# A change to a kernel

A Trainium2 kernel in raw Bass. Each change is traced through the code before it is run; then its result is given, and at the end why.

## The inputs

From the reference program:

~~~python
kernel_name = 'mk_seq_postln_d2_jaxref_r8_2a2c57'
~~~

The reference program's inputs, by name, type and shape:

~~~text
L0_attn_hidden_size: float32 [4, 256, 512]
L0_attn_Wq_c: float32 [192, 512]
L0_attn_bq_c: float32 [192]
L0_attn_Wq_up: float32 [6144, 192]
L0_attn_bq_up: float32 [6144]
L0_attn_Wkv_c: float32 [128, 512]
L0_attn_bkv_c: float32 [128]
L0_attn_Wkv_up: float32 [8192, 64]
L0_attn_bkv_up: float32 [8192]
L0_attn_Wo: float32 [512, 128]
L0_attn_bo: float32 [512]
L0_ffn_gate_wq: int32 [1376, 512]
L0_ffn_up_wq: int32 [1376, 512]
L0_ffn_down_wq: int32 [512, 1376]
L0_ffn_gate_scale: float32 [1376]
L0_ffn_up_scale: float32 [1376]
L0_ffn_down_scale: float32 [512]
L1_attn_wq: float32 [512, 6144]
L1_attn_wkv: float32 [512, 8256]
L1_attn_wo: float32 [4096, 512]
L1_ffn_W: float32 [512, 512]
L1_ffn_b: float32 [512]
L1_ffn_Wq: float32 [256, 512]
L1_ffn_Wk: float32 [256, 512]
L1_ffn_A: float32 [8, 16, 512]
L1_ffn_Bm: float32 [8, 512, 16]
~~~

## The kernel

This version passes the check below. Parts that the changes do not touch are left out, as marked.

~~~python
from contextlib import ExitStack
import numpy as np
import concourse.bass as bass
from concourse import mybir
F32 = mybir.dt.float32
F32R = mybir.dt.float32r
I32 = mybir.dt.int32
ALU = mybir.AluOpType
ACT = mybir.ActivationFunctionType
AX = mybir.AxisListType.X
P = 128
NB, S, HID = 4, 256, 512
T = NB * S
NT = T // P
KC = HID // P
HALF = 512
EPS = 1e-5
NH = 32
QL, KVL, NOPE, ROPE, VH = 192, 64, 128, 64, 128
SCALE0 = float(NOPE + ROPE) ** -0.5
W0 = 2 * P + KVL + 2 * ROPE + 2
INTER = 1376
EXACT = 256
NI = -(-INTER // P)
DN, DR, DV = 128, 64, 128
# ... lines 26 to 29 left out
def f32(ap):
    return ap.bitcast(F32)
def need(eng, sem, value):
    if isinstance(value, int) and value <= 0:
        return
    eng.wait_ge(sem, value)
# ... lines 36 to 41 left out
def has(x, n):
    return not isinstance(x, int) or 0 <= x < n
def matmul3(pe, out, w, x, start, stop):
    pe.matmul(out, w[0], x[0], start=start, stop=False, skip_group_check=True)
    pe.matmul(out, w[0], x[1], start=False, stop=False, skip_group_check=True)
    return pe.matmul(out, w[1], x[0], start=False, stop=stop, skip_group_check=True)
class Kit:
    def __init__(self, nc, ctx, tag):
        self.nc, self.ctx, self.tag = nc, ctx, tag
    def sb(self, name, shape, dt=F32):
        return self.ctx.enter_context(self.nc.sbuf_tensor(f"{self.tag}_{name}", shape, dt))
    def ps(self, name):
        return self.ctx.enter_context(self.nc.psum_tensor(f"{self.tag}_{name}", [P, 512], F32))
    def sem(self, name):
        return self.ctx.enter_context(self.nc.semaphore(f"{self.tag}_{name}"))
def build(nc, io):
    with ExitStack() as ctx:
        k = Kit(nc, ctx, "g")
        g = {
            "res": k.sb("res", [P, NT, HID]),
            "xT": (k.sb("xT_hi", [P, KC, T], F32R), k.sb("xT_lo", [P, KC, T], F32R)),
# ... lines 63 to 69 left out
            "tick": k.sem("tick"),
            "ln": {n: k.sem(n) for n in ("st", "mv", "add", "rs", "xn", "t", "hi", "lo")},
# ... lines 72 to 75 left out
        def kit(tag, memory):
            new = Kit(nc, memory, tag)
            new.sem = Kit(nc, sems, tag).sem
            return new
        norm0, norm1, norm2 = (Norm(g, n) for n in range(3))
        accs = ctx.enter_context(ExitStack())
# ... lines 82 to 89 stand in the diff
            with ExitStack() as m:
                ffn0 = FFN0(nc, kit("f", m), io, g)
                with ExitStack() as m2:
                    attention0_out(nc, kit("o", m2), g, acc, norm0, ffn0)
                accs.close()
                ffn0.run(norm0, norm1, attn1)
            with ExitStack() as m:
# ... lines 97 to 103 stand in the diff
    qb = k.sb("qb", [P, T], F32R)
    kv = (k.sb("kv_hi", [P, T], F32R), k.sb("kv_lo", [P, T], F32R))
    cs = k.sb("cs", [P, NT, P], F32R)
    with ExitStack() as ctx:
        t = Kit(nc, ctx, "p")
        xraw = t.sb("xraw", [P, KC, T])
        wraw = t.sb("wraw", [P, KC, 3 * P])
        whi = t.sb("whi", [P, KC, 3 * P], F32R)
        wlo = t.sb("wlo", [P, KC, 3 * P], F32R)
        kvraw = t.sb("kvraw", [P, T])
        bias = t.sb("bias", [P, 3])
        zero = t.sb("zero", [P, P])
# ... lines 116 to 136 stand in the diff
                sp.dma_start(g["wo"][:, :], io["wo0"]).then_inc(s_bv, 16)
            @block.gpsimd
            def _(pool):
# ... lines 140 to 145 left out
                pool.wait_ge(s_bo, 16)
                pool.wait_ge(s_res, 16)
                for j in range(NT):
# ... lines 149 to 159 stand in the diff
                    act.wait_ge(s_mm, i + 1)
                    if m == 2:
                        act.activation(kvraw[:, tok], banks[i % 2][:, :], ACT.Identity,
                                       bias=bias[:, m:m + 1]).then_inc(s_raw, 1)
                        act.wait_ge(s_raw, n + 1)
                        act.activation(kv[0][:, tok], kvraw[:, tok], ACT.Identity).then_inc(s_hi, 1)
                    else:
                        out = qa[0] if m == 0 else qb
                        act.activation(out[:, tok], banks[i % 2][:, :], ACT.Identity,
                                       bias=bias[:, m:m + 1]).then_inc(s_hi, 1)
                for n in range(2):
                    act.wait_ge(s_tr, n + 1)
                    src = banks[2 + n][:, :].rearrange("p (t l) -> p t l", l=P)
# ... lines 173 to 183 stand in the diff
                    dve.wait_ge(s_hi, i + 1)
                    if m == 2:
                        dve.tensor_tensor(kv[1][:, tok], kvraw[:, tok], f32(kv[0][:, tok]),
                                          ALU.subtract).then_inc(s_lo, 1)
                    else:
                        r = slice(0, P) if m == 0 else slice(QL - P, P)
                        hi, lo = (qa[0], qa[1]) if m == 0 else (qb, qb)
                        dve.scalar_tensor_tensor(out=lo[r, tok], in0=banks[i % 2][r, :], scalar=bias[r, m:m + 1],
                                                 in1=f32(hi[r, tok]), op0=ALU.add, op1=ALU.subtract).then_inc(s_lo, 1)
                for n in range(2):
                    dve.wait_ge(s_chi, n + 1)
                    src = banks[2 + n][:, :].rearrange("p (t l) -> p t l", l=P)
                    dve.tensor_tensor(cs[:, 4 * n:4 * n + 4, KVL:P], src[:, :, 0:KVL],
                                      f32(cs[:, 4 * n:4 * n + 4, 0:KVL]), ALU.subtract).then_inc(s_clo, 1)
                dve.wait_ge(s_bv, 32)
# ... lines 199 to 211 stand in the diff
                pe.wait_ge(s_id, 3)
                pe.wait_ge(s_raw, 2)
                for n in range(2):
# ... lines 215 to 217 left out
                    mm.then_inc(s_tr, 1)
                for acc in accs:
                    for j in range(4):
# ... lines 221 to 237 stand in the diff
        wvs = (t.sb("wv_hi", [P, VH], F32R), t.sb("wv_lo", [P, VH], F32R))
        gm = t.sb("gm", [P, 2, P])
        gms = (t.sb("gm_hi", [P, 2, P], F32R), t.sb("gm_lo", [P, 2, P], F32R))
        gb = t.sb("gb", [P, 1])
        q = [(t.sb(f"q{i}_hi", [P, HALF], F32R), t.sb(f"q{i}_lo", [P, HALF], F32R)) for i in range(2)]
        o = [(t.sb(f"o{i}_hi", [P, HALF], F32R), t.sb(f"o{i}_lo", [P, HALF], F32R)) for i in range(2)]
        pr = [t.sb(f"pr{i}", [P, 2, S]) for i in range(NB)]
        pt = [(t.sb(f"pt{i}_hi", [P, 2, S], F32R), t.sb(f"pt{i}_lo", [P, 2, S], F32R)) for i in range(NB)]
        nmax = [t.sb(f"nmax{i}", [P, 2]) for i in range(NB)]
        rsum = [t.sb(f"rsum{i}", [P, 2]) for i in range(NB)]
        rinv = [t.sb(f"rinv{i}", [P, 2]) for i in range(NB)]
        bq = t.ps("bq")
# ... lines 250 to 256 stand in the diff
        s_tmm, s_thi, s_tlo = k.sem("t_mm"), k.sem("t_hi"), k.sem("t_lo")
        s_pv, s_ohi, s_olo = k.sem("pv"), k.sem("o_hi"), k.sem("o_lo")
        s_wvh, s_wvl, s_om = k.sem("wv_hi"), k.sem("wv_lo"), k.sem("om")
# ... lines 260 to 270 left out
        with nc.Block() as block:
            @block.sync
            def _(sp):
# ... lines 274 to 281 stand in the diff
                      .then_inc(s_wv, 16)
                def fetch_part(h):
                    need(sp, s_mag, h)
                    sp.dma_start(part[:, :], parts[bass.ds(h, 1), :, :].rearrange("a p n -> (a p) n"))\
                      .then_inc(s_part, 16)
                def both(h):
# ... lines 288 to 294 stand in the diff
            @block.gpsimd
            def _(pool):
                def rope_part(h):
                    pool.wait_ge(s_w, 16 * h + 16)
                    need(pool, s_glo, h)
                    need(pool, s_qlo, 2 * h)
                    plain(pool, s_tick)
                    pool.tensor_scalar(gm[:, :, KVL:P], rope, SCALE0, None, ALU.mult)
                    pool.tensor_scalar(gb[:, :], bcols[:, 1:2], SCALE0, None, ALU.mult).then_inc(s_gpool, 1)
                def split_wv(h):
                    pool.wait_ge(s_wv, 16 * h + 16)
                    need(pool, s_om, 2 * h)
                    plain(pool, s_tick)
                    pool.tensor_copy(wvs[0][:, :], wv[:, :]).then_inc(s_wvh, 1)
                    pool.wait_ge(s_wvh, h + 1)
                    pool.tensor_tensor(wvs[1][:, :], wv[:, :], f32(wvs[0][:, :]), ALU.subtract).then_inc(s_wvl, 1)
# ... lines 311 to 326 left out
            def _(act):
                def merged(h):
                    act.wait_ge(s_graw, h + 1)
                    act.wait_ge(s_gpool, h + 1)
                    act.activation(gms[0][:, :, :], gm[:, :, :], ACT.Identity).then_inc(s_ghi, 1)
                def query(p, par):
                    act.wait_ge(s_qmm, p + 1)
                    act.activation(q[par][0][:, :], bq[:, :], ACT.Identity, bias=gb[:, :]).then_inc(s_qhi, 1)
                def exps(s, b):
                    act.wait_ge(s_max, s + 1)
                    for i in range(2):
                        m = act.activation(pr[b][:, i, :], bs[b % 2][:, i * S:(i + 1) * S], ACT.Exp,
                                           bias=nmax[b][:, i:i + 1], accum_out=rsum[b][:, i:i + 1])
                    m.then_inc(s_exp, 1)
                def probs(s, b):
                    act.wait_ge(s_tmm, s + 1)
                    act.activation(pt[b][0][:, :, :], bt[b % 2][:, :].rearrange("p (a n) -> p a n", a=2),
                                   ACT.Identity).then_inc(s_thi, 1)
                def outs(p, par):
                    act.wait_ge(s_pv, 2 * p + 2)
                    act.activation(o[par][0][:, :], bo[:, :], ACT.Identity).then_inc(s_ohi, 1)
# ... lines 348 to 366 left out
            def _(dve):
# ... lines 368 to 383 left out
                def maxes(s, b):
                    dve.wait_ge(s_smm, s + 1)
                    dve.tensor_reduce(nmax[b][:, :], bs[b % 2][:, :].rearrange("p (a n) -> p a n", a=2), AX,
                                      ALU.max, negate=True).then_inc(s_max, 1)
                def inverse(s, b):
                    dve.wait_ge(s_exp, s + 1)
                    dve.reciprocal(rinv[b][:, :], rsum[b][:, :]).then_inc(s_inv, 1)
                def probs(s, b):
                    dve.wait_ge(s_thi, s + 1)
                    dve.tensor_tensor(pt[b][1][:, :, :], bt[b % 2][:, :].rearrange("p (a n) -> p a n", a=2),
                                      f32(pt[b][0][:, :, :]), ALU.subtract).then_inc(s_tlo, 1)
                def outs(p, par):
                    dve.wait_ge(s_ohi, p + 1)
                    dve.tensor_tensor(o[par][1][:, :], bo[:, :], f32(o[par][0][:, :]), ALU.subtract)\
                       .then_inc(s_olo, 1)
# ... lines 399 to 426 left out
            def _(pe):
                def merge(h):
# ... lines 429 to 433 left out
                    pe.matmul(bq[0:KVL, 2 * KVL:2 * KVL + 1], wk, bcols[:, 0:1], start=False, stop=True,
                              skip_group_check=True).then_inc(s_gmm, 1)
                def query(h, p, c):
                    pe.wait_ge(s_glo, h + 1)
                    need(pe, s_qlo, p)
                    tok = slice(c * HALF, (c + 1) * HALF)
# ... lines 440 to 444 left out
                def scores(s, p, b):
# ... lines 446 to 448 left out
                    keys = slice(b * S, (b + 1) * S)
# ... lines 450 to 463 left out
                def values(s, p, b):
# ... lines 465 to 468 left out
                    for kt in range(2):
                        for j in range(2):
                            m = pe.matmul(out, cs[:, 2 * b + kt, :], pt[b][j][:, kt, :],
                                          start=(b % 2 == 0 and kt == 0 and j == 0), stop=(kt == 1 and j == 1),
                                          skip_group_check=True)
# ... lines 474 to 562 left out
class Norm:
    def __init__(self, g, nth):
        self.res, self.xT, self.ident, self.m, self.s = g["res"], g["xT"], g["ident"], g["m"], g["ln"]
# ... lines 566 to 575 left out
        dve.tensor_scalar(var, var, EPS, None, ALU.add).then_inc(self.s["add"], 1)
# ... lines 577 to 584 left out
    def turn(self, pe, j, banks):
        pe.wait_ge(self.s["xn"], self.tiles + j + 1)
        need(pe, self.s["lo"], self.tiles + j + 1 - len(banks))
        for c in range(KC):
            cols = slice(c * P, (c + 1) * P)
# ... lines 590 to 597 left out
    def lo(self, dve, j, banks):
        dve.wait_ge(self.s["hi"], self.tiles + j + 1)
        cols = slice(j * P, (j + 1) * P)
# ... lines 601 to 604 left out
class FFN0:
    def __init__(self, nc, k, io, g):
        self.nc, self.io, self.g = nc, io, g
        self.wi = k.sb("wi", [P, 3, HID], I32)
        self.ws = (k.sb("w_hi", [P, 3, HID], F32R), k.sb("w_lo", [P, 3, HID], F32R))
        self.gs, self.us, self.ds = k.sb("gs", [P, NI]), k.sb("us", [P, NI]), k.sb("ds", [P, HID])
# ... lines 611 to 615 left out
        self.s_whi = [k.sem(f"w{i}_hi") for i in range(3)]
        self.s_wlo = [k.sem(f"w{i}_lo") for i in range(3)]
# ... lines 618 to 643 left out
    def run(self, before, after, attn1):
        nc, k, g = self.nc, self.k, self.g
        wi, ws, gs, us, ds = self.wi, self.ws, self.gs, self.us, self.ds
        sg, h, hs, y = self.sg, self.h, self.hs, g["y"]
        s_sc, s_wlo, s_mm, s_res = self.s_sc, self.s_wlo, self.s_mm, self.s_res
        res = g["res"]
        xhi, xlo = g["xT"]
# ... lines 651 to 690 left out
        with nc.Block() as block:
# ... lines 692 to 724 left out
            def _(dve):
                dve.wait_ge(s_sc, 48)
                def take(c):
                    dve.wait_ge(s_mm[2], (c + 1) * NI)
                    need(dve, s_res, 4 * c)
                    for j in range(4):
                        dve.tensor_tensor(y[:, j, :], bd[j][:, :], ds[:, :], ALU.mult).then_inc(s_y, 1)
                def round_(n, i):
                    if has(n - 1, N):
                        dve.wait_ge(s_hhi, n)
                        dve.tensor_tensor(hs[1][:, :], h[:, :], f32(hs[0][:, :]), ALU.subtract).then_inc(s_hlo, 1)
# ... lines 736 to 765 left out
            def _(pool):
                for j in range(4):
                    pool.tensor_tensor(res[:, 4 + j, :], y[:, j, :], res[:, 4 + j, :], ALU.add).then_inc(s_add, 1)
                before.power(pool, 1)
                attn1.first_splits(pool)
                for j in range(4):
                    pool.wait_ge(s_y, j + 1)
                    pool.tensor_tensor(res[:, j, :], y[:, j, :], res[:, j, :], ALU.add).then_inc(s_res, 1)
                after.power(pool, 0)
            @block.tensor
            def _(pe):
                exact = [False]
                def products(out, w, x, w_is_moving, start, stop):
                    pairs = [(w[0], x[0]), (w[0], x[1])] + ([] if exact[0] else [(w[1], x[0])])
                    for i, (a, b) in enumerate(pairs):
                        a, b = (b, a) if w_is_moving else (a, b)
                        m = pe.matmul(out, a, b, start=start and i == 0, stop=stop and i == len(pairs) - 1,
                                      skip_group_check=True)
                    return m
                def wide(j, bank, n, tok):
                    pe.wait_ge(s_wlo[j], n + 1)
# ... lines 787 to 790 left out
                def down(n):
                    first = isinstance(n, int) and n % NI == 0
                    pe.wait_ge(s_hlo, n + 1)
                    pe.wait_ge(s_wlo[2], n + 1)
# ... lines 795 to 799 left out
                def round_(n, i):
                    if isinstance(n, int):
                        half[0] = n // NI
                    tok = slice(half[0] * HALF, (half[0] + 1) * HALF)
# ... lines 804 to 823 left out
class Attention1:
    PIECES = {"q0": 512, "k0": 512, "v": 1024, "q1": 512, "k1": 512, "o": 1024}
    QK = ("q0", "k0", "q1", "k1")
    def __init__(self, nc, k, io, g, ffn_raw):
        self.nc, self.k, self.io, self.g, self.ffn_raw = nc, k, io, g, ffn_raw
# ... lines 829 to 833 left out
        at, used = {"qk": 2 * self.off["o"]}, 2 * self.off["o"] + 2 * 4 * HALF
        self.memory = k.sb("w", [P, used + 2 * self.PIECES["o"]], F32R)
        for n in self.PIECES:
            at[n] = used if n == "o" else 2 * self.off[n]
# ... lines 838 to 844 stand in the diff
        self.s_in = {n: k.sem(f"in_{n}") for n in self.PIECES}
        self.s_whi = {n: k.sem(f"whi_{n}") for n in self.PIECES}
        self.s_wlo = {n: k.sem(f"wlo_{n}") for n in self.PIECES}
        self.s_mask = k.sem("mask")
    def load(self, sp, gr, pieces=tuple(PIECES)):
        for n in pieces:
            m = self.PIECES[n]
            need(sp, self.s_wlo[n], gr)
            a = self.off[n]
            sp.dma_start(self.raw[n][:, :], self.io["w_attn1"][bass.ds(gr, 1), :, a:a + m]
                         .rearrange("a p n -> (a p) n")).then_inc(self.s_in[n], 16)
    def split(self, pool, n, gr, used=()):
        pool.wait_ge(self.s_in[n], 16 * gr + 16)
        for sem, value in used:
# ... lines 859 to 861 left out
        pool.tensor_copy(hi[:, :], self.raw[n][:, :]).then_inc(self.s_whi[n], 1)
        pool.wait_ge(self.s_whi[n], gr + 1)
        pool.tensor_tensor(lo[:, :], self.raw[n][:, :], f32(hi[:, :]), ALU.subtract).then_inc(self.s_wlo[n], 1)
    def first_splits(self, pool):
        pool.memset(self.mask[:, :], 0.0).then_inc(self.s_mask, 1)
        pool.wait_ge(self.s_mask, 1)
        pool.affine_select(out=self.mask[:, :], in_=self.mask[:, :], compare_op=ALU.is_ge, fill=-1e30, base=0,
# ... lines 869 to 871 left out
    def run(self, k, before, after, s_res):
        nc, g = self.nc, self.g
        raw, ws, mask, QK = self.raw, self.ws, self.mask, self.QK
        s_wlo, s_mask = self.s_wlo, self.s_mask
# ... lines 876 to 886 stand in the diff
        bj = [k.ps(f"bj{i}") for i in range(3)]
        bs = [k.ps(f"bs{i}") for i in range(2)]
        bt = k.ps("bt")
        bo = [k.ps(f"bo{i}") for i in range(2)]
        s_jmm = [k.sem(f"jmm{i}") for i in range(3)]
# ... lines 892 to 898 stand in the diff
                todo[0] = "qk"
                if t < 2:
                    todo[1] = todo[2] = "v"
            if t >= 2 and has(r - 8, NSTEP):
# ... lines 903 to 918 left out
        with nc.Block() as block:
# ... lines 920 to 925 left out
            def _(pool):
                for j in range(4):
                    pool.tensor_tensor(res[:, 4 + j, :], g["y"][:, j, :], res[:, 4 + j, :], ALU.add).then_inc(s_res, 1)
# ... lines 929 to 941 left out
                pool.wait_ge(s_smm, NSTEP - 4)
                ffn1_lo(pool, self.ffn_raw)
                after.power(pool, 0)
            @block.scalar
            def _(act):
                act.preload_act_table(ACT.Exp)
                def exps(s, t):
                    act.wait_ge(s_max, s + 1)
                    for i in range(2):
                        cols = slice(i * P, (2 * i + 1) * P)
                        m = act.activation(pr[t % 2][:, cols], bs[t % 2][:, cols], ACT.Exp, bias=nmax[t % 2][:, i:i + 1],
                                           accum_out=rsum[t % 2][:, i:i + 1])
# ... lines 954 to 962 stand in the diff
                def spill(todo, banks, r, c, t):
                    for bank in banks:
                        if todo.get(bank) == "qk":
                            act.wait_ge(s_jmm[0], r + 1)
                            act.activation(qk[c][0][:, t, :], bj[0][:, :], ACT.Identity,
                                           scale=SCALE1 if t % 2 == 0 else 1.0).then_inc(s_jhi[0], 1)
                        if todo.get(bank) == "v":
                            act.wait_ge(s_jmm[bank], r + 1)
                            act.activation(v[c][0][:, 2 * t + bank - 1, :], bj[bank][:, 0:2 * DV], ACT.Identity)\
# ... lines 972 to 977 left out
                    if t == 3:
                        exps(0, 0)
                def step(gr, c, t):
                    s = 8 * gr + 4 * c + t
                    if has(s - 1, NSTEP):
                        outs(s - 1, c if t else 1 - c, (t - 1) % 4)
                    if has(s, NSTEP):
                        probs(s)
                    if has(s + 1, NSTEP):
                        exps(s + 1, (t + 1) % 4)
                    spill(work(s + 4, t), (0, 1, 2), s + 4, 1 - c, t)
                    if isinstance(gr, int) and (gr, c) == (NG - 1, 1):
                        if t == 0:
                            for bank in range(3):
                                act.wait_ge(s_jmm[bank], NSTEP)
                        ffn1_hi(act, self.ffn_raw, t)
                sweep(act, prologue, step)
            @block.vector
            def _(dve):
                def softmax_a(s, t):
                    dve.wait_ge(s_smm, s + 1)
                    bank = bs[t % 2]
# ... lines 1000 to 1008 stand in the diff
                    dve.reciprocal(rinv[t % 2][:, :], rsum[t % 2][:, :]).then_inc(s_inv, 1)
                    dve.wait_ge(s_inv, s + 1)
                    x = pr[t % 2]
                    dve.tensor_scalar(x[:, 0:P], x[:, 0:P], rinv[t % 2][:, 0:1], None, ALU.mult)
                    dve.tensor_scalar(x[:, P:3 * P], x[:, P:3 * P], rinv[t % 2][:, 1:2], None, ALU.mult)\
# ... lines 1014 to 1020 stand in the diff
                    dve.tensor_tensor(oT[c][1][:, hd, b * S:(b + 1) * S], bo[t % 2][:, 0:S],
                                      f32(oT[c][0][:, hd, b * S:(b + 1) * S]), ALU.subtract).then_inc(s_olo, 1)
                def store(todo, banks, r, c, t):
                    for bank in banks:
                        kind = todo.get(bank)
                        if kind == "qk":
                            dve.wait_ge(s_jhi[0], r + 1)
                            hi, lo = (x[:, t, :] for x in qk[c])
                            if t % 2 == 0:
                                m = dve.scalar_tensor_tensor(out=lo, in0=bj[0][:, :], scalar=SCALE1, in1=f32(hi),
                                                             op0=ALU.mult, op1=ALU.subtract)
                            else:
                                m = dve.tensor_tensor(lo, bj[0][:, :], f32(hi), ALU.subtract)
                            m.then_inc(s_jlo[0], 1)
                        elif kind == "v":
                            dve.wait_ge(s_jhi[bank], (r - t) // 2 + t + 1)
                            hi, lo = (x[:, 2 * t + bank - 1, :] for x in v[c])
                            dve.tensor_tensor(lo, bj[bank][:, 0:2 * DV], f32(hi), ALU.subtract).then_inc(s_jlo[bank], 1)
# ... lines 1039 to 1059 left out
                        dve.wait_ge(s_mask, 2)
                        softmax_a(0, 0)
                        softmax_b(0, 0)
# ... lines 1063 to 1068 stand in the diff
                        outs(s - 1, c if t else 1 - c, (t - 1) % 4)
                    if has(s, NSTEP):
                        probs(s)
                    if has(s + 1, NSTEP):
                        softmax_b(s + 1, (t + 1) % 4)
                    if isinstance(gr, int) and gr == NG and t >= 2:
                        for j in (2 * t - 4, 2 * t - 3):
                            after.stats(dve, j, (s_jlo[2], NSTEP + 4))
# ... lines 1077 to 1081 left out
            def _(pe):
                def project(todo, bank, r, gr, c, t):
                    need(pe, s_jlo[bank], r)
                    kind = todo.get(bank)
                    if kind == "qk":
                        n = QK[t]
                        pe.wait_ge(s_wlo[n], gr + 1)
                        tok = slice(c * HALF, (c + 1) * HALF)
# ... lines 1090 to 1092 left out
                    elif kind == "v":
                        pe.wait_ge(s_wlo["v"], gr + 1)
# ... lines 1095 to 1099 left out
                    elif kind == "o":
                        pe.wait_ge(s_wlo["o"], gr)
                        a = (2 * (t - 2) + bank - 1) * P
                        for hd in range(2):
                            o = tuple(x[:, hd, a:a + P] for x in oT[c])
                            w = tuple(x[:, hd * HID:(hd + 1) * HID] for x in ws["o"])
                            m = matmul3(pe, bj[bank][:, :], o, w, hd == 0, hd == 1)
                    else:
                        pe.sem_inc(s_jmm[bank], 1)
                        return
                    m.then_inc(s_jmm[bank], 1)
                def scores(s, c, t):
# ... lines 1112 to 1120 stand in the diff
                    for i in range(3):
                        cols = slice(i * P, (i + 1) * P)
                        m = pe.transpose(bt[:, cols], pr[t % 2][:, cols], ident[:, :])
                    m.then_inc(s_tmm, 1)
                def values(s, c, t):
# ... lines 1126 to 1136 stand in the diff
                    if t == 2:
                        for j in range(4, NT):
                            before.turn(pe, j, turned)
# ... lines 1140 to 1142 left out
                def step(gr, c, t):
# ... lines 1144 to 1157 left out
                    for bank in range(3):
                        if todo.get(bank) == "o":
                            if t == 2 and bank == 1:
                                pe.wait_ge(s_olo, s - 2)
# ... lines 1162 to 1168 left out
def ffn1_raw(k):
    return {"w": k.sb("wraw", [P, KC, W1F]), "bm": k.sb("braw", [P, HID]), "b": k.sb("bb", [P, HID]),
            "in": k.sem("in"), "hi": k.sem("whi"), "lo": k.sem("wlo")}
# ... lines 1172 to 1176 left out
def ffn1_hi(act, raw, t):
    if t == 0:
        act.wait_ge(raw["in"], 48)
    for c in (t, KC) if t == KC - 1 else (t,):
        w, hi, _ = ffn1_part(raw, c)
        act.activation(hi, w, ACT.Identity).then_inc(raw["hi"], 1)
def ffn1_lo(pool, raw):
    for c in range(KC + 1):
        pool.wait_ge(raw["hi"], c + 1)
        w, hi, lo = ffn1_part(raw, c)
        pool.tensor_tensor(lo, w, f32(hi), ALU.subtract).then_inc(raw["lo"], 1)
def ffn1_first_loads(sp, io, raw):
    sp.dma_start(raw["w"][:, :, :], io["w_ffn1"].rearrange("(c p) n -> p c n", p=P)).then_inc(raw["in"], 16)
    sp.dma_start(raw["bm"][:, :], io["bm1"]).then_inc(raw["in"], 16)
    sp.dma_start(raw["b"][:, :], io["b1"][None, :].to_broadcast([P, HID])).then_inc(raw["in"], 16)
def ffn1(nc, k, io, g, raw, norm):
# ... lines 1193 to 1198 left out
    xT = [(k.sb(f"xT{i}_hi", [P, HID], F32R), k.sb(f"xT{i}_lo", [P, HID], F32R)) for i in range(2)]
# ... lines 1200 to 1210 left out
    s_x, s_xb, s_tx, s_xhi, s_xlo = (k.sem(n) for n in ("x", "xb", "tx", "xhi", "xlo"))
    s_qk, s_h, s_r, s_q, s_gate, s_ex, s_wh, s_tw, s_whT, s_whl = (
        k.sem(n) for n in ("qk", "h", "r", "q", "gate", "ex", "wh", "tw", "whT", "whl"))
# ... lines 1214 to 1226 left out
    with nc.Block() as block:
# ... lines 1228 to 1256 left out
        def _(act):
            act.preload_act_table(ACT.Exp)
            def xhi(t, u):
# ... lines 1260 to 1278 left out
        def _(dve):
# ... lines 1280 to 1286 left out
            def xlo(t, u):
# ... lines 1288 to 1292 left out
            def gates_and_end(t, u, before):
                a, b = NGATE * t, NEND * (t - 1)
                now, last = has(t, NT), has(t - 1, NT)
# ... lines 1296 to 1387 left out
def _lay_out(i):
# ... lines 1389 to 1402 left out
    bias = np.zeros((NH, P, 2), f)
# ... lines 1404 to 1407 left out
    wv = wkv[:, NOPE:].transpose(0, 2, 1)
# ... lines 1409 to 1440 left out
def kernel(**inputs):
# ... lines 1442 to 1445 left out
    io = {n[3:]: nc.dram_tensor(n, x.shape, mybir.dt.from_np(x.dtype), kind="ExternalInput").ap()
          for n, x in arrays.items()}
    io["out"] = nc.dram_tensor("out", (T, HID), F32, kind="ExternalOutput").ap()
# ... lines 1449 to 1451 left out
~~~

## The check

Each version is built for the chip and then run in the instruction-level simulator with its race detector on. The run must end, and the outputs must be finite and agree with the reference within bounds. A version can fail by a data race, a semaphore race, a deadlock, NaN or inf, wrong values, a read of memory that it has not written, or a refusal by the build. The simulator fills memory that was never written with NaN and refuses most reads of bytes that still belong to an earlier tile. The race detector takes semaphore waits and drains, with what follows from them, as order. Queue order serves between TensorE's matmuls and transposes, except in the row-tile case below; on another engine it does not order a compute instruction's write after an earlier compute instruction's read, whatever the distance. It also counts as data races, when nothing orders them, two engines on one PSUM bank and 32-partition quadrant, reads included; two matmuls from different row tiles of one tiling mode into one bank and quadrant; and two Pool instructions in which different Q7 cores both read or both write the same 16 partitions, the cores being counted from each operand's start partition. A wait on an engine's compute instruction covers its earlier compute instructions. Most reads of SBUF or PSUM bytes last written under another tensor's name are refused, padding included.

## Change 1, to the kernel above

~~~diff
--- before.py
+++ after.py
@@ -82,8 +82,9 @@
         acc = [kit("a", accs).ps(f"acc{c}") for c in range(2)]
         with ExitStack() as m:
             a = kit("a", m)
-            latent = attention0_prepare(nc, a, io, g, acc)
-            attention0_heads(nc, a, io, g, latent, acc)
+            first = head_weights(a)
+            latent = attention0_prepare(nc, a, io, g, acc, first)
+            attention0_heads(nc, a, io, g, latent, acc, first)
         with ExitStack() as later:
             raw = ffn1_raw(kit("e", later))
             attn1 = Attention1(nc, kit("b", later), io, g, raw)
@@ -97,7 +98,12 @@
                 attn1.run(kit("c", m), norm1, norm2, ffn0.s_res)
             with ExitStack() as m:
                 ffn1(nc, kit("e", m), io, g, raw, norm2)
-def attention0_prepare(nc, k, io, g, accs):
+def head_weights(k):
+    return {"w": k.sb("w", [P, W0]), "wv": k.sb("wv", [P, VH]), "w_in": k.sem("w0_in"), "wv_in": k.sem("wv_in")}
+def fetch_head(sp, io, first, h):
+    sp.dma_start(first["w"][:, :], io["w_head0"][bass.ds(h, 1), :, :].rearrange("a p n -> (a p) n"))\
+      .then_inc(first["w_in"], 16)
+def attention0_prepare(nc, k, io, g, accs, first):
     res, ident = g["res"], g["ident"]
     xhi, xlo = g["xT"]
     qa = (k.sb("qa_hi", [P, T], F32R), k.sb("qa_lo", [P, T], F32R))
@@ -116,21 +122,27 @@
         bv = t.sb("bv", [P, NH])
         bo = t.sb("bo", [P, HID])
         banks = [t.ps(f"b{i}") for i in range(4)]
-        s_x, s_w = k.sem("x_in"), k.sem("w_in")
+        s_x = k.sem("x_in")
         s_xk = [k.sem(f"xk{i}") for i in range(KC)]
+        s_wk = [k.sem(f"wk{i}") for i in range(2)]
         s_res, s_bv, s_bo, s_pre = k.sem("res_in"), k.sem("bv_in"), k.sem("bo_in"), k.sem("pre")
         s_id, s_whi, s_wlo = k.sem("ident"), k.sem("whi"), k.sem("wlo")
         s_xhi, s_xlo = k.sem("xhi"), k.sem("xlo")
         s_mm, s_hi, s_lo = k.sem("p_mm"), k.sem("p_hi"), k.sem("p_lo")
         s_raw, s_tr, s_chi, s_clo = k.sem("p_raw"), k.sem("p_tr"), k.sem("p_chi"), k.sem("p_clo")
-        chunks = [(m, n) for m in (2, 0, 1) for n in range(2)]
+        chunks = [(m, n) for n in range(2) for m in (2, 0, 1)]
+        pieces = [(n, c) for n in range(2) for c in range(KC)]
         with nc.Block() as block:
             @block.sync
             def _(sp):
-                sp.dma_start(wraw[:, :, :], io["w_down0"].rearrange("(c p) n -> p c n", p=P)).then_inc(s_w, 16)
-                for c in range(KC):
-                    sp.dma_start(xraw[:, c, :], io["xT"][c * P:(c + 1) * P, :]).then_inc(s_xk[c], 16)
+                for n, c in pieces:
+                    if n == 0 and c % 2 == 0:
+                        sp.dma_start(wraw[:, c:c + 2, :], io["w_down0"][c * P:(c + 2) * P, :]
+                                     .rearrange("(c p) n -> p c n", p=P)).then_inc(s_wk[c // 2], 16)
+                    tok = slice(n * HALF, (n + 1) * HALF)
+                    sp.dma_start(xraw[:, c, tok], io["xT"][c * P:(c + 1) * P, tok]).then_inc(s_xk[c], 16)
                 sp.dma_start(bias[:, :], io["b_down0"]).then_inc(s_x, 16)
+                fetch_head(sp, io, first, 0)
                 sp.dma_start(bo[:, :], io["bo0"][None, :].to_broadcast([P, HID])).then_inc(s_bo, 16)
                 sp.dma_start(res[:, :, :], io["x"].rearrange("(t p) n -> p t n", p=P)).then_inc(s_res, 16)
                 sp.dma_start(bv[:, :], io["bv0"]).then_inc(s_bv, 16)
@@ -149,11 +161,16 @@
                     pool.tensor_tensor(res[:, j, :], res[:, j, :], bo[:, :], ALU.add).then_inc(s_pre, 1)
             @block.scalar
             def _(act):
-                act.wait_ge(s_w, 16)
-                act.activation(whi[:, :, :], wraw[:, :, :], ACT.Identity).then_inc(s_whi, 1)
-                for c in range(KC):
-                    act.wait_ge(s_xk[c], 16)
-                    act.activation(xhi[:, c, :], xraw[:, c, :], ACT.Identity).then_inc(s_xhi, 1)
+                def x_hi(n):
+                    tok = slice(n * HALF, (n + 1) * HALF)
+                    for c in range(KC):
+                        if n == 0 and c % 2 == 0:
+                            act.wait_ge(s_wk[c // 2], 16)
+                            act.activation(whi[:, c:c + 2, :], wraw[:, c:c + 2, :], ACT.Identity).then_inc(s_whi, 1)
+                        act.wait_ge(s_xk[c], 16 * n + 16)
+                        act.activation(xhi[:, c, tok], xraw[:, c, tok], ACT.Identity).then_inc(s_xhi, 1)
+                x_hi(0)
+                x_hi(1)
                 act.wait_ge(s_x, 16)
                 for i, (m, n) in enumerate(chunks):
                     tok = slice(n * HALF, (n + 1) * HALF)
@@ -173,11 +190,15 @@
                     act.activation(cs[:, 4 * n:4 * n + 4, 0:KVL], src[:, :, 0:KVL], ACT.Identity).then_inc(s_chi, 1)
             @block.vector
             def _(dve):
-                dve.wait_ge(s_whi, 1)
-                dve.tensor_tensor(wlo[:, :, :], wraw[:, :, :], f32(whi[:, :, :]), ALU.subtract).then_inc(s_wlo, 1)
-                for c in range(KC):
-                    dve.wait_ge(s_xhi, c + 1)
-                    dve.tensor_tensor(xlo[:, c, :], xraw[:, c, :], f32(xhi[:, c, :]), ALU.subtract).then_inc(s_xlo, 1)
+                for i, (n, c) in enumerate(pieces):
+                    if n == 0 and c % 2 == 0:
+                        dve.wait_ge(s_whi, c // 2 + 1)
+                        dve.tensor_tensor(wlo[:, c:c + 2, :], wraw[:, c:c + 2, :], f32(whi[:, c:c + 2, :]),
+                                          ALU.subtract).then_inc(s_wlo, 1)
+                    tok = slice(n * HALF, (n + 1) * HALF)
+                    dve.wait_ge(s_xhi, i + 1)
+                    dve.tensor_tensor(xlo[:, c, tok], xraw[:, c, tok], f32(xhi[:, c, tok]), ALU.subtract)\
+                       .then_inc(s_xlo, 1)
                 dve.wait_ge(s_x, 16)
                 for i, (m, n) in enumerate(chunks):
                     tok = slice(n * HALF, (n + 1) * HALF)
@@ -199,13 +220,13 @@
                 dve.tensor_reduce(g["bvs"][:, :], bv[:, :], AX, ALU.add).then_inc(s_clo, 1)
             @block.tensor
             def _(pe):
-                pe.wait_ge(s_wlo, 1)
                 for i, (m, n) in enumerate(chunks):
                     need(pe, s_lo, i - 1)
                     tok = slice(n * HALF, (n + 1) * HALF)
                     for c in range(KC):
-                        if i == 0:
-                            pe.wait_ge(s_xlo, c + 1)
+                        if m == 2:
+                            pe.wait_ge(s_wlo, c // 2 + 1)
+                            pe.wait_ge(s_xlo, KC * n + c + 1)
                         w = (whi[:, c, m * P:(m + 1) * P], wlo[:, c, m * P:(m + 1) * P])
                         mm = matmul3(pe, banks[i % 2][:, :], w, (xhi[:, c, tok], xlo[:, c, tok]), c == 0, c == KC - 1)
                     mm.then_inc(s_mm, 1)
@@ -221,17 +242,16 @@
                         pe.matmul(acc[:, j * P:(j + 1) * P], zero[:, :], zero[:, :], start=(j == 0), stop=False,
                                   skip_group_check=True)
     return dict(qa=qa, qb=qb, kv=kv, cs=cs)
-def attention0_heads(nc, k, io, g, lat, acc):
+def attention0_heads(nc, k, io, g, lat, acc, first):
     qa, qb, kv, cs = lat["qa"], lat["qb"], lat["kv"], lat["cs"]
     ident = g["ident"]
     NS, NPAIR = NB * NH, 2 * NH
     with ExitStack() as ctx:
         t = Kit(nc, ctx, "h")
-        w = t.sb("w", [P, W0])
+        w, wv = first["w"], first["wv"]
         wk = w[:, 2 * P:2 * P + KVL]
         rope = w[:, 2 * P + KVL:2 * P + KVL + 2 * ROPE].rearrange("p (a n) -> p a n", a=2)
         bcols = w[:, W0 - 2:W0]
-        wv = t.sb("wv", [P, VH])
         part = t.sb("part", [P, NI * 3 * HID // NH], I32)
         parts = io["w_ffn0"].rearrange("i p n -> (i p n)").rearrange("(h q m) -> h q m", h=NH, q=P)
         s_part, s_mag = k.sem("part_in"), k.sem("mag")
@@ -250,7 +270,7 @@
         bs = [t.ps(f"bs{i}") for i in range(2)]
         bt = [t.ps(f"bt{i}") for i in range(2)]
         bo = t.ps("bo")
-        s_w, s_wv, s_tick = k.sem("w0_in"), k.sem("wv_in"), g["tick"]
+        s_w, s_wv, s_tick = first["w_in"], first["wv_in"], g["tick"]
         s_gmm, s_graw, s_gpool, s_ghi, s_glo = (k.sem(x) for x in ("g_mm", "g_raw", "g_pool", "g_hi", "g_lo"))
         s_qmm, s_qhi, s_qlo = k.sem("q_mm"), k.sem("q_hi"), k.sem("q_lo")
         s_smm, s_max, s_exp, s_inv, s_norm = (k.sem(x) for x in ("s_mm", "s_max", "s_exp", "s_inv", "s_norm"))
@@ -274,8 +294,7 @@
                 def fetch(h):
                     need(sp, s_graw, h)
                     need(sp, s_gpool, h)
-                    sp.dma_start(w[:, :], io["w_head0"][bass.ds(h, 1), :, :].rearrange("a p n -> (a p) n"))\
-                      .then_inc(s_w, 16)
+                    fetch_head(sp, io, first, h)
                 def fetch_wv(h):
                     need(sp, s_wvl, h)
                     sp.dma_start(wv[:, :], io["wv_head0"][bass.ds(h, 1), :, :].rearrange("a p n -> (a p) n"))\
@@ -288,7 +307,6 @@
                     fetch(h + 1)
                     fetch_wv(h)
                     fetch_part(h)
-                fetch(0)
                 loop(sp, NH - 1, both)
                 fetch_wv(NH - 1)
                 fetch_part(NH - 1)
@@ -838,7 +856,7 @@
         def pair(start, m):
             return self.memory[:, start:start + m], self.memory[:, start + m:start + 2 * m]
         self.ws = {n: pair(at[n], m) for n, m in self.PIECES.items()}
-        self.qk0 = tuple(x.rearrange("p (a n) -> p a n", a=4) for x in pair(at["qk"], 4 * HALF))
+        self.qk0 = self.memory[:, at["qk"]:used].rearrange("p (z a n) -> p z a n", z=2, a=4)
         assert used >= 2 * (KC * W1F + HID)
         ffn_raw["memory"] = self.memory
         self.mask = k.sb("mask", [P, P])
@@ -876,11 +894,13 @@
         res, ident = g["res"], g["ident"]
         xhi, xlo = g["xT"]
         NSTEP = 8 * NG
-        qk = [self.qk0, (k.sb("qk1_hi", [P, 4, HALF], F32R), k.sb("qk1_lo", [P, 4, HALF], F32R))]
+        qk_all = [self.qk0, k.sb("qk1", [P, 2, 4, HALF], F32R)[:, :, :, :]]
+        qk = [(x[:, 0, :, :], x[:, 1, :, :]) for x in qk_all]
         v = [(k.sb(f"v{i}_hi", [P, 4, 2 * DV], F32R), k.sb(f"v{i}_lo", [P, 4, 2 * DV], F32R)) for i in range(2)]
         oT = [(k.sb(f"oT{i}_hi", [P, 2, HALF], F32R), k.sb(f"oT{i}_lo", [P, 2, HALF], F32R)) for i in range(2)]
         pr = [k.sb(f"pr{i}", [P, 3 * P]) for i in range(2)]
-        pt = (k.sb("pt_hi", [P, 3 * P], F32R), k.sb("pt_lo", [P, 3 * P], F32R))
+        pt_all = k.sb("pt", [P, 2, 3 * P], F32R)
+        pt = (pt_all[:, 0, :], pt_all[:, 1, :])
         nmax = [k.sb(f"nmax{i}", [P, 2]) for i in range(2)]
         rsum = [k.sb(f"rsum{i}", [P, 2]) for i in range(2)]
         rinv = [k.sb(f"rinv{i}", [P, 2]) for i in range(2)]
@@ -892,7 +912,8 @@
         s_jhi = [k.sem(f"jhi{i}") for i in range(3)]
         s_jlo = [k.sem(f"jlo{i}") for i in range(3)]
         s_smm, s_mk, s_max, s_exp, s_inv, s_norm = (k.sem(x) for x in ("smm", "mk", "max", "exp", "inv", "norm"))
-        s_tmm, s_thi, s_tlo, s_pv, s_ohi, s_olo = (k.sem(x) for x in ("tmm", "thi", "tlo", "pv", "ohi", "olo"))
+        s_tmm, s_thi, s_tlo, s_pv, s_osum, s_ohi, s_olo = (
+            k.sem(x) for x in ("tmm", "thi", "tlo", "pv", "osum", "ohi", "olo"))
         def work(r, t):
             todo = {}
             if has(r, NSTEP):
@@ -954,9 +975,9 @@
                     m.then_inc(s_exp, 1)
                 def probs(s):
                     act.wait_ge(s_tmm, s + 1)
-                    act.activation(pt[0][:, :], bt[:, 0:3 * P], ACT.Identity).then_inc(s_thi, 1)
+                    act.activation(pt[0], bt[:, 0:3 * P], ACT.Identity).then_inc(s_thi, 1)
                 def outs(s, c, t):
-                    act.wait_ge(s_pv, s + 1)
+                    act.wait_ge(s_osum, s + 1)
                     b, hd = t // 2, t % 2
                     act.activation(oT[c][0][:, hd, b * S:(b + 1) * S], bo[t % 2][:, 0:S], ACT.Identity)\
                        .then_inc(s_ohi, 1)
@@ -1000,9 +1021,11 @@
                     diagonal = bank[:, :].rearrange("p (a n) -> p a n", n=S)[:, :, 0:P]
                     dve.tensor_tensor(diagonal, diagonal, mask[:, :][:, None, :].to_broadcast([P, 2, P]), ALU.add)\
                        .then_inc(s_mk, 1)
-                    dve.wait_ge(s_mk, s + 1)
-                    dve.tensor_reduce(nmax[t % 2][:, 0:1], bank[:, 0:P], AX, ALU.max, negate=True)
-                    dve.tensor_reduce(nmax[t % 2][:, 1:2], bank[:, P:3 * P], AX, ALU.max, negate=True)\
+                    dve.wait_ge(s_mk, 2 * s + 1)
+                    dve.tensor_tensor(bank[:, 0:P], bank[:, 0:P], bank[:, 3 * P:4 * P], ALU.add).then_inc(s_mk, 1)
+                    dve.tensor_reduce(nmax[t % 2][:, 1:2], bank[:, P:3 * P], AX, ALU.max, negate=True)
+                    dve.wait_ge(s_mk, 2 * s + 2)
+                    dve.tensor_reduce(nmax[t % 2][:, 0:1], bank[:, 0:P], AX, ALU.max, negate=True)\
                        .then_inc(s_max, 1)
                 def softmax_b(s, t):
                     dve.wait_ge(s_exp, s + 1)
@@ -1014,7 +1037,12 @@
                        .then_inc(s_norm, 1)
                 def probs(s):
                     dve.wait_ge(s_thi, s + 1)
-                    dve.tensor_tensor(pt[1][:, :], bt[:, 0:3 * P], f32(pt[0][:, :]), ALU.subtract).then_inc(s_tlo, 1)
+                    dve.tensor_tensor(pt[1], bt[:, 0:3 * P], f32(pt[0]), ALU.subtract).then_inc(s_tlo, 1)
+                def out_sum(s, t):
+                    dve.wait_ge(s_pv, s + 1)
+                    bank = bo[t % 2]
+                    dve.tensor_tensor(bank[:, P:2 * P], bank[:, P:2 * P], bank[:, 2 * P:3 * P], ALU.add)\
+                       .then_inc(s_osum, 1)
                 def outs(s, c, t):
                     dve.wait_ge(s_ohi, s + 1)
                     b, hd = t // 2, t % 2
@@ -1063,6 +1091,8 @@
                 def step(gr, c, t):
                     s = 8 * gr + 4 * c + t
                     todo = work(s + 4, t)
+                    if has(s - 1, NSTEP):
+                        out_sum(s - 1, (t - 1) % 4)
                     if has(s + 1, NSTEP):
                         softmax_a(s + 1, (t + 1) % 4)
                     if has(s - 1, NSTEP):
@@ -1112,9 +1142,13 @@
                     b, hd = t // 2, t % 2
                     need(pe, s_exp, s - 1)
                     q = [tuple(x[:, 2 * hd, b * S + i * P:b * S + (i + 1) * P] for x in qk[c]) for i in range(2)]
-                    kk = [tuple(x[:, 2 * hd + 1, b * S:b * S + (i + 1) * P] for x in qk[c]) for i in range(2)]
-                    matmul3(pe, bs[t % 2][:, 0:P], q[0], kk[0], True, False)
-                    matmul3(pe, bs[t % 2][:, P:3 * P], q[1], kk[1], False, True).then_inc(s_smm, 1)
+                    both = tuple(x[:, 2 * hd + 1, b * S:(b + 1) * S] for x in qk[c])
+                    keys = qk_all[c][:, :, 2 * hd + 1, b * S:b * S + P]
+                    apart = bs[t % 2][:, :].rearrange("p (a n) -> p a n", n=P)[:, 0:4:3, :]
+                    pe.matmul(apart, q[0][0], keys, start=True, stop=False, skip_group_check=True)
+                    pe.matmul(bs[t % 2][:, 0:P], q[0][1], keys[:, 0, :], start=False, stop=False,
+                              skip_group_check=True)
+                    matmul3(pe, bs[t % 2][:, P:3 * P], q[1], both, False, True).then_inc(s_smm, 1)
                 def turn(s, t):
                     pe.wait_ge(s_norm, s + 1)
                     need(pe, s_tlo, s)
@@ -1126,11 +1160,13 @@
                     b, hd = t // 2, t % 2
                     pe.wait_ge(s_tlo, s + 1)
                     need(pe, s_olo, s - 1)
-                    for kt in range(2):
-                        vv = tuple(x[:, 2 * b + kt, hd * DV:(hd + 1) * DV] for x in v[c])
-                        p = tuple(x[:, 2 * kt * P:(2 + kt) * P] for x in pt)
-                        m = matmul3(pe, bo[t % 2][:, kt * P:2 * P], vv, p, kt == 0, kt == 1)
-                    m.then_inc(s_pv, 1)
+                    v0, v1 = (tuple(x[:, 2 * b + kt, hd * DV:(hd + 1) * DV] for x in v[c]) for kt in range(2))
+                    matmul3(pe, bo[t % 2][:, 0:2 * P], v0, tuple(x[:, 0:2 * P] for x in pt), True, False)
+                    last = pt_all[:, :, 2 * P:3 * P]
+                    pe.matmul(bo[t % 2][:, P:3 * P].rearrange("p (a n) -> p a n", n=P), v1[0], last, start=False,
+                              stop=False, skip_group_check=True)
+                    pe.matmul(bo[t % 2][:, P:2 * P], v1[1], last[:, 0, :], start=False, stop=True,
+                              skip_group_check=True).then_inc(s_pv, 1)
                 def prologue(t):
                     for bank in range(3):
                         project(work(t, t), bank, t, 0, 0, t)
~~~

### Trace

1. The hunks in order.
 - `build`: `head_weights(a)` creates `w`, `wv`, `w0_in` and `wv_in` before the prepare phase.
 - `fetch_head`: head-0 DMA into `w`, on `w_in`.
 - Prepare, semaphores: `s_w` becomes `s_wk[2]`; `chunks` goes n-major; `pieces` has 8 entries.
 - Prepare, SP: `wraw` in two DMAs, `xraw` in eight DMAs over the four semaphores `s_xk[c]`.
 - Prepare, ACT, DVE and PE: loops over halves, with new wait values.
 - Heads: `w` and `wv` come from `first`; `fetch(0)` is removed.
 - Attention1, storage: `qk0`, `qk1` and `pt` become joined hi/lo tensors; `s_osum` is added.
 - Attention1, DVE: an add inside `bs`, `s_mk` counted twice per step, `out_sum` inside `bo`.
 - Attention1, PE: `scores` and `values` use one wide matmul over hi and lo.

2. Head weights. SP issues `fetch_head(sp, io, first, 0)`, giving `w0_in` = 16. In the heads, `rope_part(0)` waits `16 * h + 16` = 16. `fetch(1)` first needs `s_graw` 1 and `s_gpool` 1, and the Pool increment follows its wait of 16. `rope_part(1)` waits 32. Can a later fetch fill the first count? No: `need(sp, s_gpool, h)` holds fetch 1 until Pool has passed its wait of 16. The bytes are written and read under one tensor name. `w` costs 450 × 4 = 1800 bytes and `wv` 512, small beside the phase. This closes.

3. Weight chunks. `pieces` at (0,0) loads `wraw[:, 0:2, :]` on `s_wk[0]`, and (0,2) loads `2:4` on `s_wk[1]`. Each semaphore has one DMA, and ACT waits 16. ACT writes `whi` and raises `s_whi` to 1, then 2; DVE waits `c // 2 + 1`, so 1 at c=0 and 2 at c=2. PE at m=2 waits `s_wlo` 1, 1, 2, 2. At n=1 it waits the same values again. This closes.

4. Input chunks on `s_xk`. SP runs `for n, c in pieces` with no wait anywhere in it. For c=0 the first trip issues `xraw[:, 0, 0:512]` with `.then_inc(s_xk[c], 16)`, and the fifth trip issues `xraw[:, 0, 512:1024]` on the same `s_xk[0]`. The middle trips do the same for c=1 and c=2; the last gives `s_xk[3]` its second DMA. ACT in `x_hi(0)` does `act.wait_ge(s_xk[c], 16 * n + 16)`, which is 16, then reads `xraw[:, 0, 0:512]`.

5. Can the wait of 16 be met by the other DMA's increments? Both are on the SP queue. The Trainium skill's DMA page says completion is not FIFO per issuing engine: up to 16 engines finish independently, each adding one. It says that with two DMAs in flight on one semaphore a wait for the first's count can pass before that DMA has landed, filled by early completions of the second.
 Here engine A may post its +1 for both halves while engine B has posted neither; 16 is then reached with part of the first half unlanded. What could order the second DMA after ACT's wait? SP has no wait between trips 1 and 5, so nothing does. Only the wait of 32 in `x_hi(1)` is unambiguous. The removed form had one DMA per `s_xk[c]`. Other multi-DMA counts in the printed code wait on the full total, such as `s_bv` 32 and `raw["in"]` 48. This follows to a wait that different increments can meet.

6. Remaining prepare counts. `s_xhi` reaches i+1 per piece, and DVE waits `i + 1`. PE waits `KC * n + c + 1`: 1 to 4 for n=0 and 5 to 8 for n=1, on the m=2 chunks, which come first in each half. Chunk i uses `banks[i % 2]` after `need(pe, s_lo, i - 1)`, so the chunk two back is fully read. For kv, chunks 0 and 3 give `s_raw` 1 and 2, matching `act.wait_ge(s_raw, n + 1)`. This closes.

7. Scores. `apart` takes columns 0:128 and 384:512 of `bs`; `keys` is hi and lo with the same 2 × 128 shape. `start=True` clears the bank's bits. q0hi·khi lands in 0:128 and q0hi·klo in 384:512. q0lo·khi adds in 0:128, and `matmul3(..., False, True)` overwrites 128:384, where the bits are clear, then accumulates. The arithmetic needs column 384 added to column 0, which DVE does.

8. The DVE add: `dve.tensor_tensor(bank[:, 0:P], bank[:, 0:P], bank[:, 3 * P:4 * P], ALU.add)`. Is it legal? Both inputs are in PSUM. The Trainium skill's PSUM page says a VectorE instruction may take at most one tensor input from PSUM, and that a second one reads as zeros with no error. On the chip the hi·lo term would be lost. Whether the builder refuses it or the simulator computes it is not stated. `out_sum` has the same form on `bo`. This is a second fault, of uncertain outcome in this check.

9. Order around it. `s_mk` reaches 2s+1 after the mask and 2s+2 after the add; the waits match. The max over P:3P needs only the mask. The max over 0:P waits for the add. `s_max` is raised on the last one, covering both.

10. Values. v0 starts columns 0:256; v1hi against `last` adds in 128:256 and overwrites 256:384; v1lo·pthi adds in 128:256. `out_sum` waits `s_pv` s+1, ACT waits `s_osum` s+1, and PE reuses the bank after `s_olo`. DVE's earlier `out_sum(s - 1)` needs values of step s−1, whose `s_tlo` came from DVE's previous step. No cycle shows in the printed lines; the order inside the PE `step` is left out.

11. Joined storage. `qk0` spans 2 × 4 × 512 = 4096 elements, exactly `at["qk"]` to `used` as initialised; hi and lo keep their old places. `pt` halves are 384 elements each. This closes.

12. Weighing. The `s_xk` sharing is present at the kernel's very start on every schedule, as an unordered pair of increments against a wait of 16. The two-PSUM-input add comes far later in the run, unless the build itself refuses it, which no stated message supports. The forecast is a semaphore race at `s_xk`, with a build refusal as the main alternative.

Verdict before the run: it fails with a semaphore race (chance of passing: 15 in 100).

### Result

The version was refused by the build.

~~~text
AssertionError: tensor_tensor: in0 and in1 cannot both be in PSUM; an instruction reads at most one non-scalar input from PSUM (copy one to SBUF first)
  line 1110, in _: sweep(dve, prologue, step)
  line 932, in sweep: prologue(t)
  line 1089, in prologue: softmax_a(0, 0)
  line 1025, in softmax_a: dve.tensor_tensor(bank[:, 0:P], bank[:, 0:P], bank[:, 3 * P:4 * P], ALU.add).then_inc(s_mk, 1)
~~~

## Trying a fix

Step 8 found this: the message's line 1025 is the add inside `bs`, with `in0` and `in1` both in PSUM. `out_sum` repeats it on `bo`. Each second input needs an ordered SBUF copy. The patch also closes step 5's `s_xk` race, which the refusal hid, by one SP wait.

~~~diff
--- before.py
+++ after.py
@@ -141,4 +141,5 @@
                                      .rearrange("(c p) n -> p c n", p=P)).then_inc(s_wk[c // 2], 16)
                     tok = slice(n * HALF, (n + 1) * HALF)
+                    need(sp, s_xk[c], 16 * n)
                     sp.dma_start(xraw[:, c, tok], io["xT"][c * P:(c + 1) * P, tok]).then_inc(s_xk[c], 16)
                 sp.dma_start(bias[:, :], io["b_down0"]).then_inc(s_x, 16)
@@ -902,4 +903,5 @@
         pt_all = k.sb("pt", [P, 2, 3 * P], F32R)
         pt = (pt_all[:, 0, :], pt_all[:, 1, :])
+        sadd, oadd = k.sb("sadd", [P, P]), k.sb("oadd", [P, P])
         nmax = [k.sb(f"nmax{i}", [P, 2]) for i in range(2)]
         rsum = [k.sb(f"rsum{i}", [P, 2]) for i in range(2)]
@@ -978,5 +980,5 @@
                     act.activation(pt[0], bt[:, 0:3 * P], ACT.Identity).then_inc(s_thi, 1)
                 def outs(s, c, t):
-                    act.wait_ge(s_osum, s + 1)
+                    act.wait_ge(s_osum, 2 * s + 2)
                     b, hd = t // 2, t % 2
                     act.activation(oT[c][0][:, hd, b * S:(b + 1) * S], bo[t % 2][:, 0:S], ACT.Identity)\
@@ -1019,9 +1021,10 @@
                     dve.wait_ge(s_smm, s + 1)
                     bank = bs[t % 2]
+                    dve.tensor_copy(sadd[:, :], bank[:, 3 * P:4 * P])
                     diagonal = bank[:, :].rearrange("p (a n) -> p a n", n=S)[:, :, 0:P]
                     dve.tensor_tensor(diagonal, diagonal, mask[:, :][:, None, :].to_broadcast([P, 2, P]), ALU.add)\
                        .then_inc(s_mk, 1)
                     dve.wait_ge(s_mk, 2 * s + 1)
-                    dve.tensor_tensor(bank[:, 0:P], bank[:, 0:P], bank[:, 3 * P:4 * P], ALU.add).then_inc(s_mk, 1)
+                    dve.tensor_tensor(bank[:, 0:P], bank[:, 0:P], sadd[:, :], ALU.add).then_inc(s_mk, 1)
                     dve.tensor_reduce(nmax[t % 2][:, 1:2], bank[:, P:3 * P], AX, ALU.max, negate=True)
                     dve.wait_ge(s_mk, 2 * s + 2)
@@ -1042,5 +1045,7 @@
                     dve.wait_ge(s_pv, s + 1)
                     bank = bo[t % 2]
-                    dve.tensor_tensor(bank[:, P:2 * P], bank[:, P:2 * P], bank[:, 2 * P:3 * P], ALU.add)\
+                    dve.tensor_copy(oadd[:, :], bank[:, 2 * P:3 * P]).then_inc(s_osum, 1)
+                    dve.wait_ge(s_osum, 2 * s + 1)
+                    dve.tensor_tensor(bank[:, P:2 * P], bank[:, P:2 * P], oadd[:, :], ALU.add)\
                        .then_inc(s_osum, 1)
                 def outs(s, c, t):
~~~

Each add now reads one PSUM input. The wait on `s_mk` 2s+1 covers the copy into `sadd`; `s_osum` now counts twice, and ACT waits 2s+2. Each temporary is reused only after a wait covering its last read. SP holds each second input half until the first has landed. The new risks are 1024 bytes of SBUF per partition and order in left-out lines; the forecast is a pass. Chance of passing: 77 in 100.

The patched version passed the check.

The run confirms that the patched version passes, though not on a chip. Both adds now take one PSUM input, so the patch cures the fault and keeps the wide matmuls. That `s_xk` held a race "which the refusal hid" is step 5's argument: no run reported it or tested that hunk alone. A semaphore per piece would also close it.

## Why change 1 failed

The deciding rule is that one VectorE instruction may take at most one tensor input from PSUM; it comes from the Trainium skill's PSUM page, and the build enforces it on `tensor_tensor`. Before the change, PE summed all three products of `matmul3` in place by accumulation. The only VectorE add on these score columns was the mask's, whose second input `mask` lies in SBUF; the output block had no VectorE add.

On a chip. The build refuses this version, so no program exists and nothing reaches a chip.

The trace in hindsight. Step 8 found the cause and cited the rule, but added "Whether the builder refuses it or the simulator computes it is not stated", and step 12 then ranked it below the shared `s_xk`. The ranking went wrong on order. The list of failures includes a refusal by the build, and the build comes before any run, so an illegal operand that the builder checks is met before any semaphore race. The false part of step 12 is its forecast of a semaphore race; its own exception, "unless the build itself refuses it", is what happened. Its "no stated message supports" was true of what was shown before the run.

Steps 4 and 5 describe a real hazard: two DMAs can be in flight on `s_xk[c]` while ACT waits for 16. The second DMA's increments are ordered neither after ACT's wait nor after the increments that the wait counted. Whether the detector reports this was not run by itself: the failing version never reached a run, and the patched version has SP wait for the first half before it issues the second. Step 5's aside that other multi-DMA counts "wait on the full total" is too wide: `s_w` takes one DMA per head and is waited on at `16 * h + 16`, and there SP's `need` holds the next fetch, as step 2 found.

To carry over. When a change adds a VectorE instruction on PSUM data, trace its tensor inputs to their allocations and refuse two from PSUM; pointer scalars do not count, nor, by the PSUM page, do the inputs of the `MATCH_VALUE_LOAD` + `FIND_INDEX_8` and `MATCH_VALUE_LOAD` + `MATCH_REPLACE_8` pairs. Where the builder checks the operand, as it does for `tensor_tensor`, rank the fault ahead of any race, since the build comes before the run.
